# Moving the LayerNorm apply from the Pool engine to ScalarE, with new statistics steps and a new interleaving of norms, query products and transposes

A Trainium2 kernel in raw Bass, reviewed for correctness before it was run.

## The reference

~~~python
import numpy as np
import jax
import jax.numpy as jnp
def _softmax(x, axis=-1):
    return jax.nn.softmax(x, axis=axis)
def _gelu(x):
    return jax.nn.gelu(x, approximate=True)
def _silu(x):
    return jax.nn.silu(x)
def _sigmoid(x):
    return jax.nn.sigmoid(x)
def _layernorm(x, axis=-1, eps=1e-05):
    m = jnp.mean(x, axis=axis, keepdims=True)
    v = jnp.var(x, axis=axis, keepdims=True)
    return (x - m) / jnp.sqrt(v + eps)
def _scatter_add(tgt, idx, src, axis=0):
    return tgt.at[idx].add(src)
def _segment_sum(src, seg, n):
    return jax.ops.segment_sum(src, seg, n)
kernel_name = 'mk_flamingo_gated_d1_seqx_r2_40905b'
def setup_inputs(seed: int=0):
    np.random.seed(seed)
    _w = jnp.asarray
    def _rec_inputs():
        import jax
        import jax.numpy as jnp
        _rk = jax.random.key(seed)
        x = -0.0002928 + 1 * jax.random.normal(jax.random.fold_in(_rk, 1), (4, 2048, 512), jnp.float32)
        _lenS = 2048 - jax.random.randint(jax.random.fold_in(_rk, 7), (4,), 0, max(1, 2048 // 4) + 1, jnp.int32)
        _lenS2 = 154 - jax.random.randint(jax.random.fold_in(_rk, 8), (4,), 0, max(1, 154 // 4) + 1, jnp.int32)
        _ctx_1024P = jax.random.normal(jax.random.fold_in(_rk, 11), (4, 16, 512), jnp.float32)
        _ctx_1024c = jax.random.dirichlet(jax.random.fold_in(_rk, 511), 0.3 * jnp.ones((16,), jnp.float32), (4, 154))
        _ctx_1024t = jnp.einsum('bsk,bkd->bsd', _ctx_1024c, _ctx_1024P)
        _ctx_1024t = _ctx_1024t * jax.lax.rsqrt(jnp.mean(jnp.square(_ctx_1024t)) + 1e-12) * 0.953939
        ctx_1024 = 4.13588e-05 + 0.999923 * (_ctx_1024t + 0.3 * jax.random.normal(jax.random.fold_in(_rk, 611), (4, 154, 512), jnp.float32))
        _g = jax.random.normal(jax.random.fold_in(_rk, 9001), (2, 1), jnp.float32)
        _g = jnp.sign(_g) * jnp.maximum(jnp.abs(_g), 1.0) + (_g == 0) * 1.0
        g_xattn = _g[0]
        g_ffn = _g[1]
        return (x, ctx_1024, g_xattn, g_ffn)
    x, ctx_1024, g_xattn, g_ffn = _rec_inputs()
    def _L0_xattn_setup():
        import jax, jax.numpy as jnp
        import numpy as np
        D_MODEL = 512
        N_HEADS = 16
        D_HEAD = D_MODEL // N_HEADS
        key = jax.random.key(seed)
        ks = jax.random.split(key, 6)
        query = jax.random.normal(ks[0], (2, 1024, D_MODEL), dtype=jnp.float32)
        context = jax.random.normal(ks[1], (2, 2048, D_MODEL), dtype=jnp.float32)
        s = 1.0 / np.sqrt(D_MODEL)
        Wq = jax.random.normal(ks[2], (D_MODEL, D_MODEL), dtype=jnp.float32) * s
        Wk = jax.random.normal(ks[3], (D_MODEL, D_MODEL), dtype=jnp.float32) * s
        Wv = jax.random.normal(ks[4], (D_MODEL, D_MODEL), dtype=jnp.float32) * s
        Wo = jax.random.normal(ks[5], (D_MODEL, D_MODEL), dtype=jnp.float32) * s
        return {'query': query, 'context': context, 'Wq': Wq, 'Wk': Wk, 'Wv': Wv, 'Wo': Wo}
    _L0_xattn_all = _L0_xattn_setup()
    _L0_xattn_in = {k: v for k, v in _L0_xattn_all.items() if k in ('Wq', 'Wk', 'Wv', 'Wo')}
    del _L0_xattn_all
    def _L0_ffn_setup():
        import jax, jax.numpy as jnp
        import numpy as np
        DIM = 512
        def _reference_tuple_inner(x, W_r, W_k, W_v, mu_r, mu_k):
            B, T, C = x.shape
            x_prev = jnp.concatenate([jnp.zeros((B, 1, C), x.dtype), x[:, :-1, :]], axis=1)
            xr = mu_r * x + (1.0 - mu_r) * x_prev
            xk = mu_k * x + (1.0 - mu_k) * x_prev
            r = jax.nn.sigmoid(jnp.einsum('btc,dc->btd', xr, W_r))
            k = jnp.einsum('btc,dc->btd', xk, W_k)
            k_act = jnp.square(jax.nn.relu(k))
            out = r * jnp.einsum('btc,dc->btd', k_act, W_v)
            new_state = x[:, -1, :]
            return (out, new_state)
        key = jax.random.key(seed)
        ks = jax.random.split(key, 6)
        B, T, C = (8, 1024, DIM)
        x = jax.random.normal(ks[0], (B, T, C), dtype=jnp.float32)
        s = 1.0 / np.sqrt(C)
        W_r = jax.random.uniform(ks[1], (C, C), jnp.float32, -s, s)
        W_k = jax.random.uniform(ks[2], (C, C), jnp.float32, -s, s)
        W_v = jax.random.uniform(ks[3], (C, C), jnp.float32, -s, s)
        mu_r = jax.random.uniform(ks[4], (C,), jnp.float32)
        mu_k = jax.random.uniform(ks[5], (C,), jnp.float32)
        return {'x': x, 'W_r': W_r, 'W_k': W_k, 'W_v': W_v, 'mu_r': mu_r, 'mu_k': mu_k}
    _L0_ffn_all = _L0_ffn_setup()
    _L0_ffn_in = {k: v for k, v in _L0_ffn_all.items() if k in ('W_r', 'W_k', 'W_v', 'mu_r', 'mu_k')}
    del _L0_ffn_all
    return {'x': x, 'ctx_1024': ctx_1024, 'g_xattn': g_xattn, 'g_ffn': g_ffn, 'L0_xattn_Wq': _L0_xattn_in['Wq'], 'L0_xattn_Wk': _L0_xattn_in['Wk'], 'L0_xattn_Wv': _L0_xattn_in['Wv'], 'L0_xattn_Wo': _L0_xattn_in['Wo'], 'L0_ffn_W_r': _L0_ffn_in['W_r'], 'L0_ffn_W_k': _L0_ffn_in['W_k'], 'L0_ffn_W_v': _L0_ffn_in['W_v'], 'L0_ffn_mu_r': _L0_ffn_in['mu_r'], 'L0_ffn_mu_k': _L0_ffn_in['mu_k']}
def reference(x, ctx_1024, g_xattn, g_ffn, L0_xattn_Wq, L0_xattn_Wk, L0_xattn_Wv, L0_xattn_Wo, L0_ffn_W_r, L0_ffn_W_k, L0_ffn_W_v, L0_ffn_mu_r, L0_ffn_mu_k):
    import jax
    import jax.numpy as jnp
    def _L0_xattn_ref(query, context, Wq, Wk, Wv, Wo):
        import jax, jax.numpy as jnp
        import numpy as np
        D_MODEL = 512
        N_HEADS = 16
        D_HEAD = D_MODEL // N_HEADS
        B, T_q, D = query.shape
        T_c = context.shape[1]
        Q = (query @ Wq.T).reshape(B, T_q, N_HEADS, D_HEAD)
        K = (context @ Wk.T).reshape(B, T_c, N_HEADS, D_HEAD)
        V = (context @ Wv.T).reshape(B, T_c, N_HEADS, D_HEAD)
        scale = jnp.sqrt(jnp.asarray(D_HEAD, dtype=query.dtype))
        scores = jnp.einsum('bqhd,bkhd->bhqk', Q, K) / scale
        attn = jax.nn.softmax(scores, axis=-1)
        out = jnp.einsum('bhqk,bkhd->bqhd', attn, V).reshape(B, T_q, D)
        return out @ Wo.T
    def _L0_ffn_ref(x, W_r, W_k, W_v, mu_r, mu_k):
        import jax, jax.numpy as jnp
        import numpy as np
        DIM = 512
        def _reference_tuple_inner(x, W_r, W_k, W_v, mu_r, mu_k):
            B, T, C = x.shape
            x_prev = jnp.concatenate([jnp.zeros((B, 1, C), x.dtype), x[:, :-1, :]], axis=1)
            xr = mu_r * x + (1.0 - mu_r) * x_prev
            xk = mu_k * x + (1.0 - mu_k) * x_prev
            r = jax.nn.sigmoid(jnp.einsum('btc,dc->btd', xr, W_r))
            k = jnp.einsum('btc,dc->btd', xk, W_k)
            k_act = jnp.square(jax.nn.relu(k))
            out = r * jnp.einsum('btc,dc->btd', k_act, W_v)
            new_state = x[:, -1, :]
            return (out, new_state)
        return _reference_tuple_inner(x, W_r, W_k, W_v, mu_r, mu_k)[0]
    x = x + jnp.tanh(g_xattn[0]) * _L0_xattn_ref(_layernorm(x, axis=-1), ctx_1024, L0_xattn_Wq, L0_xattn_Wk, L0_xattn_Wv, L0_xattn_Wo)
    x = x + jnp.tanh(g_ffn[0]) * _L0_ffn_ref(_layernorm(x, axis=-1), L0_ffn_W_r, L0_ffn_W_k, L0_ffn_W_v, L0_ffn_mu_r, L0_ffn_mu_k)
    return x
_drawn_inputs = setup_inputs
def setup_inputs(seed=0):
    import zlib
    import numpy as np
    out = dict(_drawn_inputs(seed))
    spreads = {}
    factors = {'L0_ffn_W_r': 3.328, 'L0_ffn_mu_r': 7.489}
    for name, (base, spread) in spreads.items():
        noise = np.random.default_rng([zlib.crc32(name.encode()), seed]).standard_normal(out[name].shape)
        drawn = base * np.exp(spread * noise) if base else spread * noise
        out[name] = jnp.asarray(drawn.astype(out[name].dtype))
    for name, factor in factors.items():
        out[name] = (out[name] * factor).astype(out[name].dtype)
    return out
~~~

## The kernel before

This version passed the check below.

Parts that the change does not touch are left out, as marked.

~~~python
from contextlib import ExitStack
import concourse.bass as bass
from concourse import mybir
F32 = mybir.dt.float32
F32R = mybir.dt.float32r
F16 = mybir.dt.float16
ALU = mybir.AluOpType
ACT = mybir.ActivationFunctionType
AX = mybir.AxisListType
HI, LO = 0, 1
PRODUCTS = ((HI, HI), (HI, LO), (LO, HI))
def flamingo_block(nc, x, ctx_tokens, g_xattn, g_ffn, Wq, Wk, Wv, Wo, W_r, W_k, W_v, mu_r, mu_k, out):
    B, T, D = x.shape
    S = ctx_tokens.shape[1]
    H = 16
    DH = D // H
    P = 128
    C = D // P
    G = H // 4
    N = 512
    TT = N // P
    BLOCKS = B * T // N
    PER_BATCH = T // N
    TAIL = 32
    OVER = P + TAIL - S
    SCALE = float(DH) ** -0.5
    EPS = 1e-5
    assert D == C * P == 512 and DH == 32 and C == G == TT and P < S <= P + TAIL and T % N == 0
    x_tiles = x.rearrange("b (n t p) d -> (b n) t p d", t=TT, p=P)
    out_tiles = out.rearrange("b (n t p) d -> (b n) t p d", t=TT, p=P)
    k_scratch = nc.dram_tensor("k_scratch", [B, P, 2, G, 2 * P], F32, kind="Internal").ap()
    v_scratch = nc.dram_tensor("v_scratch", [B, P, 2, D], F16, kind="Internal").ap()
    vt_scratch = nc.dram_tensor("vt_scratch", [B, TAIL, 2, D], F16, kind="Internal").ap()
    with ExitStack() as ctx:
        def sb(name, shape, dt):
            return ctx.enter_context(nc.sbuf_tensor(name, shape, dt))
        def psum(name):
            return ctx.enter_context(nc.psum_tensor(name, [P, 512], F32))
        def sem(name):
            return ctx.enter_context(nc.semaphore(name))
# ... lines 41 to 50 left out
        ones_tail = sb("ones_tail", [P, 4, DH], F16)
        xa = sb("xa", [P, 3, D], F32)
        x1 = sb("x1", [P, TT, D], F32)
        ring = sb("ring", [P, 6 * N], F32)
        tmp = sb("tmp", [P, 2, N], F32)
# ... lines 56 to 61 left out
        mask = sb("mask", [P, 1], F32)
        minus_half = sb("minus_half", [P, 1], F32)
        flag = sb("flag", [P, BLOCKS], F32)
        carry = sb("carry", [P, C], F32)
        mu = sb("mu", [P, 2, C], F32)
        gate = sb("gate", [P, 4], F32)
        gate_tanh = sb("gate_tanh", [P, 2], F32)
        stats = sb("stats", [P, 2, TT, 6], F32)
        mv = sb("mv", [P, 2, TT, 2], F32)
        nm = sb("nm", [P, 2, TT], F32)
        ve = sb("ve", [P, 2, TT], F32)
        rstd = sb("rstd", [P, 2, TT], F32)
        p32 = ring[:, 0:N]
        pq = ring[:, N:6 * N].bitcast(F16).rearrange("p (c s n) -> p c s n", c=5, s=2)
        X2W = N + 1
        x2 = ring[:, 0:C * X2W].rearrange("p (c n) -> p c n", c=C)
        xk32, xr32 = ring[:, C * X2W:C * X2W + N], tmp[:, 1, :]
        s_bank = [psum(f"s_bank{n}") for n in range(3)]
        o_bank, d_bank = psum("o_bank"), psum("d_bank")
        g_bank = [psum(f"g_bank{n}") for n in range(3)]
        consts_ready = sem("consts_ready")
        chain = {n: sem(f"chain_{n}") for n in ("pool", "act")}
        small_loaded = sem("small_loaded")
        gates_ready = sem("gates_ready")
        nat_loaded = [sem("nat_loaded0"), sem("nat_loaded1")]
# ... lines 87 to 89 left out
        ctx_loaded = sem("ctx_loaded")
        ctx_transposed = sem("ctx_transposed")
        ctx_hi = sem("ctx_hi")
        ctx_lo = sem("ctx_lo")
        kv_done = sem("kv_done")
        kv_hi = sem("kv_hi")
        kv_lo = sem("kv_lo")
        kv_stored = sem("kv_stored")
        kv_loaded = sem("kv_loaded")
        xa_loaded = [sem(f"xa_loaded{t}") for t in range(TT)]
        x1_loaded = [sem(f"x1_loaded{t}") for t in range(TT)]
        out_stored = [sem(f"out_stored{t}") for t in range(TT)]
        bn_ready, aggr_ready, mean_ready, var_eps_ready, rstd_ready = (
            [sem(f"{n}{which}") for which in (1, 2)] for n in ("bn_ready", "aggr_ready", "mean_ready", "var_eps_ready", "rstd_ready"))
        dve_small = sem("dve_small")
        xn1_ready = sem("xn1_ready")
        xn2_ready = sem("xn2_ready")
        xT_done, xT_hi, xT_lo = sem("xT_done"), sem("xT_hi"), sem("xT_lo")
        q_done, q_hi, q_lo = sem("q_done"), sem("q_hi"), sem("q_lo")
        max_done = sem("max_done")
        reduced = sem("reduced")
        mm_ready, mT_done, mT_ready = sem("mm_ready"), sem("mT_done"), sem("mT_ready")
        scores_done = sem("scores_done")
        p_hi, p_full, p_lo = sem("p_hi"), sem("p_full"), sem("p_lo")
        av_done = sem("av_done")
        recip_ready, attn32_ready = sem("recip_ready"), sem("attn32_ready")
        attn_hi, attn_lo = sem("attn_hi"), sem("attn_lo")
        wo_done, x1_ready = sem("wo_done"), sem("x1_ready")
        x2_done, x2_ready = sem("x2_done"), sem("x2_ready")
        x2_first, carry_ready = sem("x2_first"), sem("carry_ready")
        diff_ready = sem("diff_ready")
# ... lines 121 to 124 left out
        XT_BANK, WO_BANK, Q_BANK = (0, 1, 2, 1), (0, 1, 2, 0), (2, 0, 1, 2)
        K_BANK, R_BANK, V_BANK = (0, 1, 2, 0), (1, 0, 2, 1), (2, 1, 0, 2)
        MAX_UNITS, SCORE_UNITS = TT * (G + 1), G * 5
        S_UNITS = MAX_UNITS + 1 + SCORE_UNITS + TT
        assert S_UNITS % 3 == 0
        KV_LOADS = 13
        weights = (("wk", Wk, buf1), ("wv", Wv, buf2), ("wq", Wq, WqT), ("wk2", W_k, WkT2), ("wr", W_r, WrT),
                   ("wv2", W_v, WvT2), ("wo", Wo, WoT))
        nat = (x1, ring[:, 0:C * D].rearrange("p (c n) -> p c n", c=C))
        block = ctx.enter_context(nc.Block())
        def later(eng, semaphore, value):
            if not isinstance(value, int) or value > 0:
                eng.wait_ge(semaphore, value)
        spare = {eng.engine: eng.alloc_register("spare") for eng in (nc.vector, nc.gpsimd)}
        def wait_apart(eng, semaphore, value):
            eng.wait_ge(semaphore, value)
            if not isinstance(value, int):
                eng.reg_mov(spare[eng.engine], 0)
        @block.sync
        def _(sp):
            for col, g in enumerate((g_xattn, g_ffn)):
                sp.dma_start(gate[:, col:col + 1], g.rearrange("(a n) -> a n", a=1).to_broadcast([P, 1])).then_inc(small_loaded, 16)
            for n, m in enumerate((mu_r, mu_k)):
                sp.dma_start(mu[:, n, :], m.rearrange("(c p) -> p c", p=P), allow_slow_non_contiguous=True).then_inc(small_loaded, 16)
            for n, (_, w, _) in enumerate(weights):
                if n >= 2:
                    sp.wait_ge(w_transposed, C * (n - 1))
                sp.dma_start(nat[n % 2][:, :, :], w.rearrange("(o p) i -> p o i", p=P)).then_inc(nat_loaded[n % 2], 16)
            with sp.Fori(0, B) as b:
                sp.wait_ge(ctx_transposed, b * 2)
                sp.dma_start(xa[:, 0, :], ctx_tokens[b, 0:P, :]).then_inc(ctx_loaded, 16)
                sp.dma_start(xa[:, 1, :], ctx_tokens[b, S - P:S, :]).then_inc(ctx_loaded, 16)
                sp.wait_ge(kv_lo, b * (G + 2) + G + 2)
                sp.wait_ge(kv_hi, b * (G + 2) + G + 2)
# ... lines 159 to 161 left out
            def load_xa(i, t):
                sp.dma_start(xa[:, t % 3, :], x_tiles[i, t]).then_inc(xa_loaded[t], 16)
            def load_x1(i, t):
                later(sp, out_stored[t], 16 * i)
                sp.dma_start(x1[:, t, :], x_tiles[i, t]).then_inc(x1_loaded[t], 16)
            def load_kv(i):
                later(sp, av_done, i * G)
# ... lines 169 to 175 left out
            def store_out(i, t):
                sp.wait_ge(out_ready, i * TT + t + 1)
                sp.dma_start(out_tiles[i, t], x1[:, t, :]).then_inc(out_stored[t], 16)
            sp.wait_ge(ctx_transposed, 2 * B)
            for t in range(3):
                load_xa(0, t)
            sp.wait_ge(kv_stored, 48 * B)
            load_kv(0)
            sp.wait_ge(xT_done, 1)
            load_xa(0, 3)
            def step(i, ffn, pre):
                if pre:
                    sp.wait_ge(xT_done, (i + 1) * TT)
                    load_xa(i + 1, 0)
                    for t in (1, 2):
                        later(sp, x2_done, (i - 1) * TT + t + 2)
                        load_xa(i + 1, t)
                for t in range(TT):
                    if t == TT - 1 and pre:
                        load_kv(i + 1)
                    if ffn:
                        store_out(i - 1, t)
                    load_x1(i, t)
                if pre:
                    sp.wait_ge(xT_done, (i + 1) * TT + 1)
                    load_xa(i + 1, 3)
            step(0, False, True)
# ... lines 203 to 207 left out
            for t in range(TT):
                sp.wait_ge(out_stored[t], 16 * BLOCKS)
        @block.gpsimd
        def _(pool):
            done = [0]
            def link(ins):
                done[0] += 1
                ins.then_inc(chain["pool"], 1)
                pool.wait_ge(chain["pool"], done[0])
            link(nc.gpsimd.memset(ident[:, :], 0.0))
            link(nc.gpsimd.affine_select(out=ident[:, :], in_=ident[:, :], compare_op=ALU.not_equal, fill=1.0,
                                         base=0, pattern=[[-1, P]], channel_multiplier=1))
            heads = th[:, :].rearrange("p (h s) -> p h s", h=H)
            link(nc.gpsimd.memset(heads, 0.0))
            link(nc.gpsimd.affine_select(out=heads, in_=heads, compare_op=ALU.not_equal, fill=-1.0,
                                         base=0, pattern=[[-1, H], [0, TAIL]], channel_multiplier=1))
            link(nc.gpsimd.memset(ones_main[:, :], 1.0))
            link(nc.gpsimd.memset(ones_tail[:, :, :], 1.0))
            link(nc.gpsimd.affine_select(out=ones_tail[:, :, :], in_=ones_tail[:, :, :], compare_op=ALU.is_ge, fill=0.0,
                                         base=-OVER, pattern=[[-DH, 4], [0, DH]], channel_multiplier=1))
            link(nc.gpsimd.affine_select(out=ones_tail[:, :, :], in_=ones_tail[:, :, :], compare_op=ALU.is_ge, fill=0.0,
                                         base=DH - 1, pattern=[[DH, 4], [0, DH]], channel_multiplier=-1))
            link(nc.gpsimd.memset(mask[:, :], 1.0))
            link(nc.gpsimd.affine_select(out=mask[:, :], in_=mask[:, :], compare_op=ALU.is_ge, fill=0.0,
                                         base=-(P - TAIL + OVER), pattern=[[0, 1]], channel_multiplier=1))
            link(nc.gpsimd.memset(minus_half[:, :], -0.5))
            link(nc.gpsimd.memset(flag[:, :], 1.0))
            link(nc.gpsimd.memset(flag[:, 0:BLOCKS:PER_BATCH], 0.0))
            link(nc.gpsimd.memset(carry[:, :], 0.0))
            link(nc.gpsimd.memset(mm[:, :, :], 0.0))
            link(nc.gpsimd.memset(k_pad[:].bitcast(F32), 0.0))
            link(nc.gpsimd.memset(k_tail[:].bitcast(F32), 0.0))
            nc.gpsimd.memset(v_tail[:, :, :, :, :], 0.0).then_inc(consts_ready, 1)
            def norm(which, i, t, src, dst, ready):
                n = i * TT + t + 1
                wait_apart(pool, mean_ready[which], n)
                nc.gpsimd.tensor_scalar(ve[:, which, t:t + 1], mv[:, which, t, 1:2], EPS, 1.0, ALU.add, ALU.mult).then_inc(var_eps_ready[which], 1)
                pool.wait_ge(var_eps_ready[which], n)
                nc.gpsimd.tensor_tensor(rstd[:, which, t:t + 1], ve[:, which, t:t + 1], minus_half[:, :], ALU.pow).then_inc(rstd_ready[which], 1)
                wait_apart(pool, rstd_ready[which], n)
                nc.gpsimd.tensor_scalar(dst, src, nm[:, which, t:t + 1], rstd[:, which, t:t + 1], ALU.add, ALU.mult).then_inc(ready, 1)
            def norm1(i, t):
                norm(0, i, t, xa[:, t % 3, :], xa[:, t % 3, :], xn1_ready)
            def norm2(i, t, pre):
                if t >= 2:
                    pool.wait_ge(x2_done, i * TT + t - 1)
                elif pre:
                    pool.wait_ge(xT_done, (i + 1) * TT + t + 2)
                norm(1, i, t, x1[:, t, :], xa[:, 1 + t % 2, :], xn2_ready)
            def mix(i):
                pool.wait_ge(x2_ready, i * TT + TT)
                pool.wait_ge(x2_first, i + 1)
                later(pool, out_ready, i * TT)
                for c in range(C):
                    if c >= 1:
                        pool.wait_ge(xr_mixed, i * C + c)
                    nc.gpsimd.tensor_tensor(th[:, :], x2[:, c, 1:N + 1], x2[:, c, 0:N], ALU.subtract).then_inc(diff_ready, 1)
                    pool.wait_ge(xr_hi, i * C + c + 1)
                    nc.gpsimd.tensor_tensor(buf2[:, LO, c, :], xr32, buf2[:, HI, c, :].bitcast(F32), ALU.subtract).then_inc(xr_lo, 1)
            def k2_low(i, c):
                pool.wait_ge(k2_hi, i * C + c + 1)
                nc.gpsimd.tensor_tensor(buf1[:, LO, c, :], tmp[:, c % 2, :], buf1[:, HI, c, :].bitcast(F32), ALU.subtract).then_inc(k2_lo, 1)
            def attn_low(i, g):
                pool.wait_ge(attn_hi, i * G + g + 1)
                nc.gpsimd.tensor_tensor(buf3[:, LO, g, :], tmp[:, 1, :], buf3[:, HI, g, :].bitcast(F32), ALU.subtract).then_inc(attn_lo, 1)
            for t in range(TT):
                norm1(0, t)
            def step(i, ffn, pre):
                if ffn:
                    for c in range(C):
                        k2_low(i - 1, c)
                if pre:
                    for t in range(3):
                        norm1(i + 1, t)
                for g in range(G):
                    attn_low(i, g)
                if pre:
                    norm1(i + 1, 3)
                for t in range(TT):
                    norm2(i, t, pre)
                mix(i)
            step(0, False, True)
            with pool.Fori(1, BLOCKS - 1) as i:
                step(i, True, True)
            step(BLOCKS - 1, True, False)
            for c in range(C):
                k2_low(BLOCKS - 1, c)
        @block.scalar
        def _(act):
            act.wait_ge(small_loaded, 64)
            nc.scalar.activation(gate_tanh[:, 0:2], gate[:, 0:2], ACT.Tanh).then_inc(gates_ready, 1)
            def high(dst, src, done):
                nc.scalar.activation(dst, src, ACT.Copy).then_inc(done, 1)
            for n, (_, _, wT) in enumerate(weights):
                for c in range(C):
# ... lines 303 to 305 left out
            with act.Fori(0, B) as b:
                for m in range(2):
                    act.wait_ge(ctx_transposed, 2 * b + m + 1)
                    act.wait_ge(kv_done, b * (G + 2))
                    high(buf3[:, HI, :, P * m:P * m + P], g_bank[m][:, :].rearrange("p (c n) -> p c n", c=C), ctx_hi)
                for g in range(G):
                    act.wait_ge(kv_done, b * (G + 2) + g + 1)
                    act.wait_ge(kv_stored, 48 * b)
                    high(buf4[:, HI, g, 0:2 * P], s_bank[g % 3][:, 0:2 * P], kv_hi)
                act.wait_ge(kv_done, b * (G + 2) + G + 1)
                high(tmp[:, 0, 0:D // 2].bitcast(F16), s_bank[1][:, :], kv_hi)
                act.wait_ge(kv_done, b * (G + 2) + G + 2)
                nc.scalar.activation(tmp[P - TAIL:P, 1, 0:D // 2].bitcast(F16), s_bank[2][P - TAIL:P, :], ACT.Copy,
                                     scale=mask[P - TAIL:P, :]).then_inc(kv_hi, 1)
            def xT_high(i, t):
                act.wait_ge(xT_done, i * TT + t + 1)
                high(buf1[:, HI, :, P * t:P * t + P], g_bank[XT_BANK[t]][:, :].rearrange("p (c n) -> p c n", c=C), xT_hi)
            def q_high(i, g):
                act.wait_ge(q_done, i * G + g + 1)
                high(buf4[:, HI, g, :], g_bank[Q_BANK[g]][:, :], q_hi)
            def k_square(i, c):
                act.wait_ge(k_done, i * C + c + 1)
                if c >= 2:
                    act.wait_ge(k2_lo, i * C + c - 1)
                else:
                    act.wait_ge(xr_lo, (i + 1) * C)
                nc.scalar.activation(tmp[:, c % 2, :], g_bank[K_BANK[c]][:, :], ACT.Relu).then_inc(relu_ready, 1)
# ... lines 333 to 336 left out
            def exps(i, g):
                for n in range(5):
# ... lines 339 to 341 left out
                    if n == 0:
# ... lines 343 to 345 left out
                        later(act, av_done, i * G + g)
                    nc.scalar.activation(pq[:, n, HI, :], bank[:, :], ACT.Exp, scale=SCALE).then_inc(p_hi, 1)
                    if n or g:
                        act.wait_ge(p_lo, u)
                    nc.scalar.activation(p32, bank[:, :], ACT.Exp, scale=SCALE).then_inc(p_full, 1)
            def tanh_r(i, t):
                act.wait_ge(r_done, i * TT + t + 1)
                if t:
                    act.wait_ge(out_ready, i * TT + t)
                else:
                    act.wait_ge(xr_mixed, (i + 1) * C)
                nc.scalar.activation(th[:, :], g_bank[R_BANK[t]][:, :], ACT.Tanh, scale=0.5).then_inc(th_ready, 1)
            def attn_high(i, g):
                act.wait_ge(attn32_ready, i * G + g + 1)
                high(buf3[:, HI, g, :], tmp[:, 1, :], attn_hi)
            def x2_copy(i, t):
                act.wait_ge(x2_done, i * TT + t + 1)
                act.wait_ge(p_lo, (i + 1) * 5 * G)
                act.wait_ge(av_done, (i + 1) * G)
                nc.scalar.activation(x2[:, :, 1 + P * t:1 + P * t + P],
                                     s_bank[(MAX_UNITS + 1 + SCORE_UNITS + t) % 3][:, :].rearrange("p (c n) -> p c n", c=C),
                                     ACT.Copy).then_inc(x2_ready, 1)
            def mix_high(i):
                for c in range(C):
                    act.wait_ge(xk_mixed, i * C + c + 1)
                    high(buf3[:, HI, c, :], xk32, xk_hi)
                    act.wait_ge(xr_mixed, i * C + c + 1)
                    high(buf2[:, HI, c, :], xr32, xr_hi)
            def mT_copy(i):
                act.wait_ge(mT_done, i + 1)
                high(mT[:, :], s_bank[MAX_UNITS % 3][:, :], mT_ready)
            act.wait_ge(kv_stored, 48 * B)
            for t in range(TT):
                xT_high(0, t)
            for g in range(G):
                q_high(0, g)
            def step(i, ffn, pre):
                if ffn:
                    for c in range(C):
                        k_square(i - 1, c)
                mT_copy(i)
                for g in range(G):
                    exps(i, g)
                    if ffn:
                        tanh_r(i - 1, g)
                    if g:
                        attn_high(i, g - 1)
                attn_high(i, G - 1)
                if pre:
                    for t in range(TT):
                        xT_high(i + 1, t)
                    for g in range(G):
                        q_high(i + 1, g)
                for t in range(TT):
                    x2_copy(i, t)
                mix_high(i)
            step(0, False, True)
            with act.Fori(1, BLOCKS - 1) as i:
                step(i, True, True)
            step(BLOCKS - 1, True, False)
            for c in range(C):
                k_square(BLOCKS - 1, c)
            for t in range(TT):
                tanh_r(BLOCKS - 1, t)
        @block.vector
        def _(dve):
            def low(dst, src, hi, done):
                nc.vector.tensor_tensor(dst, src, hi.bitcast(F32), ALU.subtract).then_inc(done, 1)
            dve.wait_ge(consts_ready, 1)
            nc.vector.tensor_copy(negsel[:, :, :].rearrange("p h s -> p (h s)"), th[:, :]).then_inc(dve_small, 1)
            dve.wait_ge(gates_ready, 1)
            nc.vector.tensor_scalar(gate[:, 2:3], gate_tanh[:, 0:1], 1.0, None, ALU.mult).then_inc(dve_small, 1)
            nc.vector.tensor_scalar(gate[:, 3:4], gate_tanh[:, 1:2], 0.5, None, ALU.mult).then_inc(dve_small, 1)
            dve.wait_ge(dve_small, 3)
            for n, (_, _, wT) in enumerate(weights):
# ... lines 421 to 424 left out
            with dve.Fori(0, B) as b:
# ... lines 426 to 430 left out
                    dve.wait_ge(kv_hi, b * (G + 2) + g + 1)
                    low(buf4[:, LO, g, 0:2 * P], s_bank[g % 3][:, 0:2 * P], buf4[:, HI, g, 0:2 * P], kv_lo)
                dve.wait_ge(kv_hi, b * (G + 2) + G + 1)
                nc.vector.tensor_tensor(tmp[:, 0, D // 2:D].bitcast(F16), s_bank[1][:, :], tmp[:, 0, 0:D // 2].bitcast(F16),
                                        ALU.subtract).then_inc(kv_lo, 1)
                dve.wait_ge(kv_hi, b * (G + 2) + G + 2)
                tail = slice(P - TAIL, P)
                nc.vector.scalar_tensor_tensor(tmp[tail, 1, D // 2:D].bitcast(F16), s_bank[2][tail, :], mask[tail, :],
                                               tmp[tail, 1, 0:D // 2].bitcast(F16), ALU.mult, ALU.subtract).then_inc(kv_lo, 1)
            def moments(which, i, t, src):
                n = i * TT + t + 1
                nc.vector.bn_stats(stats[:, which, t, :], src).then_inc(bn_ready[which], 1)
                wait_apart(dve, bn_ready[which], n)
                nc.vector.bn_aggr(mv[:, which, t, :], stats[:, which, t, :]).then_inc(aggr_ready[which], 1)
                dve.wait_ge(aggr_ready[which], n)
                nc.vector.tensor_scalar(nm[:, which, t:t + 1], mv[:, which, t, 0:1], -1.0, None, ALU.mult).then_inc(mean_ready[which], 1)
            def moments1(i, t):
                dve.wait_ge(xa_loaded[t], 16 * (i + 1))
                moments(0, i, t, xa[:, t % 3, :])
            def xT_low(i, t):
                dve.wait_ge(xT_hi, i * TT + t + 1)
                cols = slice(P * t, P * t + P)
                src = g_bank[XT_BANK[t]][:, :].rearrange("p (c n) -> p c n", c=C)
                nc.vector.tensor_tensor(buf1[:, LO, :, cols], src, buf1[:, HI, :, cols].bitcast(F32), ALU.subtract).then_inc(xT_lo, 1)
            def q_low(i, g):
                dve.wait_ge(q_hi, i * G + g + 1)
                low(buf4[:, LO, g, :], g_bank[Q_BANK[g]][:, :], buf4[:, HI, g, :], q_lo)
            def reduce_max(i):
                later(dve, mT_done, i)
                for t in range(TT):
                    for g in range(G + 1):
# ... lines 462 to 464 left out
                        if g < G:
                            nc.vector.reduce_max(mm[:, t, 4 * g:4 * g + 4], bank[:, :].rearrange("p (h s) -> p h s", h=4), AX.X).then_inc(reduced, 1)
                        else:
                            nc.vector.reduce_max(mx[:, t, :], bank[:, :].rearrange("p (h s) -> p h s", h=H), AX.X).then_inc(reduced, 1)
                dve.wait_ge(reduced, (i + 1) * MAX_UNITS)
                nc.vector.tensor_tensor(mm[:, :, 0:H], mm[:, :, 0:H], mx[:, :, :], ALU.max).then_inc(mm_ready, 1)
            def p_low(i, g):
                for n in range(5):
                    dve.wait_ge(p_full, i * 5 * G + 5 * g + n + 1)
                    nc.vector.tensor_tensor(pq[:, n, LO, :], p32, pq[:, n, HI, :], ALU.subtract).then_inc(p_lo, 1)
            def attend(i, g):
                dve.wait_ge(av_done, i * G + g + 1)
                if g:
                    dve.wait_ge(attn32_ready, i * G + g)
                    dve.wait_ge(attn_lo, i * G + g)
                nc.vector.reciprocal(tmp[:, 0, :], d_bank[:, :]).then_inc(recip_ready, 1)
                dve.wait_ge(recip_ready, i * G + g + 1)
                nc.vector.tensor_tensor(tmp[:, 1, :], o_bank[:, :], tmp[:, 0, :], ALU.mult).then_inc(attn32_ready, 1)
            def output(i, t):
                dve.wait_ge(th_ready, i * TT + t + 1)
                dve.wait_ge(v_done, i * TT + t + 1)
                nc.vector.scalar_tensor_tensor(th[:, :], th[:, :], 1.0, g_bank[V_BANK[t]][:, :], ALU.add, ALU.mult).then_inc(u_ready, 1)
                dve.wait_ge(u_ready, i * TT + t + 1)
                nc.vector.scalar_tensor_tensor(x1[:, t, :], th[:, :], gate[:, 3:4], x1[:, t, :], ALU.mult, ALU.add).then_inc(out_ready, 1)
            def residual(i, t):
                dve.wait_ge(x1_loaded[t], 16 * (i + 1))
                dve.wait_ge(wo_done, i * TT + t + 1)
                nc.vector.scalar_tensor_tensor(x1[:, t, :], g_bank[WO_BANK[t]][:, :], gate[:, 2:3], x1[:, t, :], ALU.mult, ALU.add).then_inc(x1_ready, 1)
                dve.wait_ge(x1_ready, i * TT + t + 1)
                moments(1, i, t, x1[:, t, :])
            def first_column(i):
                dve.wait_ge(av_done, (i + 1) * G)
                dve.wait_ge(p_lo, (i + 1) * 5 * G)
                later(dve, carry_ready, i)
                nc.vector.tensor_scalar(x2[:, :, 0], carry[:, :], flag[:, bass.ds(i, 1)], None, ALU.mult).then_inc(x2_first, 1)
            def keep_carry(i):
                dve.wait_ge(x2_ready, (i + 1) * TT)
                dve.wait_ge(x2_first, i + 1)
                nc.vector.tensor_copy(carry[:, :], x2[:, :, N]).then_inc(carry_ready, 1)
            def mix(i):
                for c in range(C):
                    dve.wait_ge(diff_ready, i * C + c + 1)
                    if c:
                        dve.wait_ge(xk_hi, i * C + c)
                        dve.wait_ge(xk_lo, i * C + c)
                    nc.vector.scalar_tensor_tensor(xk32, th[:, :], mu[:, 1, c:c + 1], x2[:, c, 0:N], ALU.mult, ALU.add).then_inc(xk_mixed, 1)
                    if c:
                        dve.wait_ge(xr_lo, i * C + c)
                    else:
                        dve.wait_ge(attn_lo, (i + 1) * G)
                    nc.vector.scalar_tensor_tensor(xr32, th[:, :], mu[:, 0, c:c + 1], x2[:, c, 0:N], ALU.mult, ALU.add).then_inc(xr_mixed, 1)
                    dve.wait_ge(xk_hi, i * C + c + 1)
                    low(buf3[:, LO, c, :], xk32, buf3[:, HI, c, :], xk_lo)
# ... lines 518 to 525 left out
            for g in range(G):
                q_low(0, g)
            def step(i, ffn, pre):
                reduce_max(i)
                if pre:
                    for t in range(3):
                        moments1(i + 1, t)
                if ffn:
                    dve.wait_ge(k2_lo, i * C)
                for g in range(G):
                    p_low(i, g)
                    if g and ffn:
                        output(i - 1, g - 1)
                    attend(i, g)
                if ffn:
                    output(i - 1, TT - 1)
                if pre:
                    for t in range(3):
                        xT_low(i + 1, t)
# ... lines 545 to 562 left out
        def _(pe):
            def product(dst, stationary, moving, chunks, order=PRODUCTS):
                last = (len(order) - 1, chunks - 1)
                for n, (s, m) in enumerate(order):
                    for c in range(chunks):
                        ins = nc.tensor.matmul(dst, stationary(s, c), moving(m, c), start=(n, c) == (0, 0), stop=(n, c) == last)
                return ins
            def transposed(dst, tiles):
                for n, tile in enumerate(tiles):
                    ins = nc.tensor.transpose(dst[:, P * n:P * n + P], tile, ident[:, :])
# ... lines 573 to 584 left out
            with pe.Fori(0, B) as b:
                pe.wait_ge(ctx_loaded, 32 * b + 32)
                pe.wait_ge(ctx_lo, 2 * b)
                for m in range(2):
                    transposed(g_bank[m], [xa[:, m, cols(c)] for c in range(C)]).then_inc(ctx_transposed, 1)
                pe.wait_ge(ctx_lo, 2 * b + 2)
                pe.wait_ge(kv_lo, (G + 2) * b)
# ... lines 592 to 600 left out
            def xT(i, t):
                pe.wait_ge(xn1_ready, i * TT + t + 1)
                transposed(g_bank[XT_BANK[t]], [xa[:, t % 3, cols(c)] for c in range(C)]).then_inc(xT_done, 1)
            def query(i, g):
                if g == 0:
# ... lines 606 to 626 left out
            def scores(i, g):
                for n in range(5):
# ... lines 629 to 634 left out
                    if n < 4:
                        keys = [k_pad[:, s, g, n, :] for s in (HI, LO)]
                        shift = negsel[:, 4 * g + n, 0:1].to_broadcast([P, P])
                    else:
                        keys = [k_tail[:, s, g, :, :].rearrange("p j s -> p (j s)") for s in (HI, LO)]
                        shift = negsel[:, 4 * g:4 * g + 4, :].rearrange("p h s -> p (h s)")
# ... lines 641 to 645 left out
            def values(i, g):
                pe.wait_ge(p_lo, i * SCORE_UNITS + 5 * g + 5)
                later(pe, attn32_ready, i * G + g)
                for n in range(2):
                    for k, (s, q) in enumerate(PRODUCTS):
                        for j in range(4):
                            v = v_main[:, s, DH * (4 * g + j):DH * (4 * g + j + 1)] if n == 0 else v_tail[:, s, g, j, :]
                            nc.tensor.matmul(o_bank[DH * j:DH * j + DH, :], v, pq[:, 4 if n else j, q, :],
                                             start=(n, k) == (0, 0), stop=(n, k) == (1, 2))
                for n in range(2):
                    for q in (HI, LO):
                        for j in range(4):
                            one = ones_main[:, :] if n == 0 else ones_tail[:, j, :]
                            ins = nc.tensor.matmul(d_bank[DH * j:DH * j + DH, :], one, pq[:, 4 if n else j, q, :],
                                                   start=(n, q) == (0, HI), stop=(n, q) == (1, LO))
                ins.then_inc(av_done, 1)
            def project(i, t):
                if t == 0:
                    pe.wait_ge(attn_lo, (i + 1) * G)
                product(g_bank[WO_BANK[t]][:, :], lambda s, c: buf3[:, s, c, cols(t)], lambda m, c: WoT[:, m, c, :], C).then_inc(wo_done, 1)
            def x2_transposed(i, t):
                pe.wait_ge(xn2_ready, i * TT + t + 1)
                if t < 3:
                    pe.wait_ge(p_full, i * SCORE_UNITS + SCORE_UNITS - 2 + t)
                else:
                    pe.wait_ge(x2_ready, i * TT + 1)
                transposed(s_bank[(MAX_UNITS + 1 + SCORE_UNITS + t) % 3], [xa[:, 1 + t % 2, cols(c)] for c in range(C)]).then_inc(x2_done, 1)
            def ffn_k(i, c):
                if c == 0:
# ... lines 675 to 696 left out
            def step(i, ffn, pre):
# ... lines 698 to 704 left out
                for g in range(G):
# ... lines 706 to 709 left out
                    if ffn:
                        ffn_v(i - 1, g)
                if pre:
                    for t in range(3):
                        if ffn:
                            pe.wait_ge(*((u_ready, i * TT - 1), (th_ready, i * TT), (u_ready, i * TT))[t])
                        xT(i + 1, t)
                else:
                    pe.wait_ge(u_ready, i * TT)
                for t in range(TT):
                    if t < 3 and pre:
                        pe.wait_ge(xT_lo, (i + 1) * TT + t + 1)
                    if t == 3:
                        pe.wait_ge(x1_ready, i * TT + 1)
                    project(i, t)
                if pre:
                    pe.wait_ge(x1_ready, i * TT + 2)
                    xT(i + 1, 3)
                    for g in range(G):
                        pe.wait_ge(*((x1_ready, i * TT + 3), (x1_ready, i * TT + 4), (xT_lo, (i + 2) * TT), (q_lo, (i + 1) * G + 1))[g])
                        query(i + 1, g)
                for t in range(TT):
                    x2_transposed(i, t)
            step(0, False, True)
            with pe.Fori(1, BLOCKS - 1) as i:
                step(i, True, True)
            step(BLOCKS - 1, True, False)
            pe.wait_ge(x1_ready, BLOCKS * TT)
            for c in range(C):
                ffn_k(BLOCKS - 1, c)
            for t in range(TT):
                ffn_r(BLOCKS - 1, t)
                ffn_v(BLOCKS - 1, t)
NAMES = ("x", "ctx_1024", "g_xattn", "g_ffn", "L0_xattn_Wq", "L0_xattn_Wk", "L0_xattn_Wv", "L0_xattn_Wo",
         "L0_ffn_W_r", "L0_ffn_W_k", "L0_ffn_W_v", "L0_ffn_mu_r", "L0_ffn_mu_k")
def kernel(**inputs):
# ... lines 746 to 750 left out
    for name in NAMES:
        a = np.ascontiguousarray(inputs[name])
        arrays[f"in_{name}"] = a
        args.append(nc.dram_tensor(f"in_{name}", a.shape, mybir.dt.from_np(a.dtype), kind="ExternalInput").ap())
    out = nc.dram_tensor("out_0", arrays["in_x"].shape, F32, kind="ExternalOutput").ap()
# ... lines 756 to 758 left out
~~~

## The change

The change takes both full-width LayerNorm applies off GpSimd and runs them on ScalarE as one `ACT.Identity` with a per-partition `scale=rstd` and `bias=nb`. GpSimd keeps only [P, 1] work: `ve = var + eps`, `rstd = ve ** -0.5`, `nb = nm * rstd`. VectorE forms the negated mean from the two half means in `stats`, which puts a useful instruction between `bn_stats` and `bn_aggr`, so the `wait_apart` register move goes away. ScalarE and TensorE are re-ordered so that the second norm and its transposes interleave with the next block's query products.

~~~diff
--- before.py
+++ after.py
@@ -70,8 +70,10 @@
         mv = sb("mv", [P, 2, TT, 2], F32)
         nm = sb("nm", [P, 2, TT], F32)
         ve = sb("ve", [P, 2, TT], F32)
         rstd = sb("rstd", [P, 2, TT], F32)
+        nb = sb("nb", [P, 2, TT], F32)
+        eps = sb("eps", [P, 1], F32)
         p32 = ring[:, 0:N]
         pq = ring[:, N:6 * N].bitcast(F16).rearrange("p (c s n) -> p c s n", c=5, s=2)
         X2W = N + 1
         x2 = ring[:, 0:C * X2W].rearrange("p (c n) -> p c n", c=C)
@@ -98,10 +100,11 @@
         kv_loaded = sem("kv_loaded")
         xa_loaded = [sem(f"xa_loaded{t}") for t in range(TT)]
         x1_loaded = [sem(f"x1_loaded{t}") for t in range(TT)]
         out_stored = [sem(f"out_stored{t}") for t in range(TT)]
-        bn_ready, aggr_ready, mean_ready, var_eps_ready, rstd_ready = (
-            [sem(f"{n}{which}") for which in (1, 2)] for n in ("bn_ready", "aggr_ready", "mean_ready", "var_eps_ready", "rstd_ready"))
+        bn_ready, sum_ready, aggr_ready, mean_ready, var_eps_ready, rstd_ready, norm_ready = (
+            [sem(f"{n}{which}") for which in (1, 2)]
+            for n in ("bn_ready", "sum_ready", "aggr_ready", "mean_ready", "var_eps_ready", "rstd_ready", "norm_ready"))
         dve_small = sem("dve_small")
         xn1_ready = sem("xn1_ready")
         xn2_ready = sem("xn2_ready")
         xT_done, xT_hi, xT_lo = sem("xT_done"), sem("xT_hi"), sem("xT_lo")
@@ -134,13 +137,8 @@
         block = ctx.enter_context(nc.Block())
         def later(eng, semaphore, value):
             if not isinstance(value, int) or value > 0:
                 eng.wait_ge(semaphore, value)
-        spare = {eng.engine: eng.alloc_register("spare") for eng in (nc.vector, nc.gpsimd)}
-        def wait_apart(eng, semaphore, value):
-            eng.wait_ge(semaphore, value)
-            if not isinstance(value, int):
-                eng.reg_mov(spare[eng.engine], 0)
         @block.sync
         def _(sp):
             for col, g in enumerate((g_xattn, g_ffn)):
                 sp.dma_start(gate[:, col:col + 1], g.rearrange("(a n) -> a n", a=1).to_broadcast([P, 1])).then_inc(small_loaded, 16)
@@ -230,31 +228,24 @@
             link(nc.gpsimd.memset(mask[:, :], 1.0))
             link(nc.gpsimd.affine_select(out=mask[:, :], in_=mask[:, :], compare_op=ALU.is_ge, fill=0.0,
                                          base=-(P - TAIL + OVER), pattern=[[0, 1]], channel_multiplier=1))
             link(nc.gpsimd.memset(minus_half[:, :], -0.5))
+            link(nc.gpsimd.memset(eps[:, :], EPS))
             link(nc.gpsimd.memset(flag[:, :], 1.0))
             link(nc.gpsimd.memset(flag[:, 0:BLOCKS:PER_BATCH], 0.0))
             link(nc.gpsimd.memset(carry[:, :], 0.0))
             link(nc.gpsimd.memset(mm[:, :, :], 0.0))
             link(nc.gpsimd.memset(k_pad[:].bitcast(F32), 0.0))
             link(nc.gpsimd.memset(k_tail[:].bitcast(F32), 0.0))
             nc.gpsimd.memset(v_tail[:, :, :, :, :], 0.0).then_inc(consts_ready, 1)
-            def norm(which, i, t, src, dst, ready):
+            def norm(which, i, t):
                 n = i * TT + t + 1
-                wait_apart(pool, mean_ready[which], n)
-                nc.gpsimd.tensor_scalar(ve[:, which, t:t + 1], mv[:, which, t, 1:2], EPS, 1.0, ALU.add, ALU.mult).then_inc(var_eps_ready[which], 1)
+                pool.wait_ge(mean_ready[which], n)
+                nc.gpsimd.tensor_tensor(ve[:, which, t:t + 1], mv[:, which, t, 1:2], eps[:, :], ALU.add).then_inc(var_eps_ready[which], 1)
                 pool.wait_ge(var_eps_ready[which], n)
                 nc.gpsimd.tensor_tensor(rstd[:, which, t:t + 1], ve[:, which, t:t + 1], minus_half[:, :], ALU.pow).then_inc(rstd_ready[which], 1)
-                wait_apart(pool, rstd_ready[which], n)
-                nc.gpsimd.tensor_scalar(dst, src, nm[:, which, t:t + 1], rstd[:, which, t:t + 1], ALU.add, ALU.mult).then_inc(ready, 1)
-            def norm1(i, t):
-                norm(0, i, t, xa[:, t % 3, :], xa[:, t % 3, :], xn1_ready)
-            def norm2(i, t, pre):
-                if t >= 2:
-                    pool.wait_ge(x2_done, i * TT + t - 1)
-                elif pre:
-                    pool.wait_ge(xT_done, (i + 1) * TT + t + 2)
-                norm(1, i, t, x1[:, t, :], xa[:, 1 + t % 2, :], xn2_ready)
+                pool.wait_ge(rstd_ready[which], n)
+                nc.gpsimd.tensor_tensor(nb[:, which, t:t + 1], nm[:, which, t:t + 1], rstd[:, which, t:t + 1], ALU.mult).then_inc(norm_ready[which], 1)
             def mix(i):
                 pool.wait_ge(x2_ready, i * TT + TT)
                 pool.wait_ge(x2_first, i + 1)
                 later(pool, out_ready, i * TT)
@@ -270,22 +261,22 @@
             def attn_low(i, g):
                 pool.wait_ge(attn_hi, i * G + g + 1)
                 nc.gpsimd.tensor_tensor(buf3[:, LO, g, :], tmp[:, 1, :], buf3[:, HI, g, :].bitcast(F32), ALU.subtract).then_inc(attn_lo, 1)
             for t in range(TT):
-                norm1(0, t)
+                norm(0, 0, t)
             def step(i, ffn, pre):
                 if ffn:
                     for c in range(C):
                         k2_low(i - 1, c)
                 if pre:
                     for t in range(3):
-                        norm1(i + 1, t)
+                        norm(0, i + 1, t)
                 for g in range(G):
                     attn_low(i, g)
-                if pre:
-                    norm1(i + 1, 3)
                 for t in range(TT):
-                    norm2(i, t, pre)
+                    norm(1, i, t)
+                    if t == 1 and pre:
+                        norm(0, i + 1, 3)
                 mix(i)
             step(0, False, True)
             with pool.Fori(1, BLOCKS - 1) as i:
                 step(i, True, True)
@@ -316,8 +307,20 @@
                 high(tmp[:, 0, 0:D // 2].bitcast(F16), s_bank[1][:, :], kv_hi)
                 act.wait_ge(kv_done, b * (G + 2) + G + 2)
                 nc.scalar.activation(tmp[P - TAIL:P, 1, 0:D // 2].bitcast(F16), s_bank[2][P - TAIL:P, :], ACT.Copy,
                                      scale=mask[P - TAIL:P, :]).then_inc(kv_hi, 1)
+            def norm1(i, t):
+                act.wait_ge(norm_ready[0], i * TT + t + 1)
+                nc.scalar.activation(xa[:, t % 3, :], xa[:, t % 3, :], ACT.Identity, bias=nb[:, 0, t:t + 1],
+                                     scale=rstd[:, 0, t:t + 1]).then_inc(xn1_ready, 1)
+            def norm2(i, t, pre):
+                if t >= 2:
+                    act.wait_ge(x2_done, i * TT + t - 1)
+                elif pre:
+                    act.wait_ge(xT_done, (i + 1) * TT + t + 2)
+                act.wait_ge(norm_ready[1], i * TT + t + 1)
+                nc.scalar.activation(xa[:, 1 + t % 2, :], x1[:, t, :], ACT.Identity, bias=nb[:, 1, t:t + 1],
+                                     scale=rstd[:, 1, t:t + 1]).then_inc(xn2_ready, 1)
             def xT_high(i, t):
                 act.wait_ge(xT_done, i * TT + t + 1)
                 high(buf1[:, HI, :, P * t:P * t + P], g_bank[XT_BANK[t]][:, :].rearrange("p (c n) -> p c n", c=C), xT_hi)
             def q_high(i, g):
@@ -374,10 +377,14 @@
             def mT_copy(i):
                 act.wait_ge(mT_done, i + 1)
                 high(mT[:, :], s_bank[MAX_UNITS % 3][:, :], mT_ready)
             act.wait_ge(kv_stored, 48 * B)
-            for t in range(TT):
+            for t in range(3):
+                norm1(0, t)
+            for t in range(3):
                 xT_high(0, t)
+            norm1(0, 3)
+            xT_high(0, 3)
             for g in range(G):
                 q_high(0, g)
             def step(i, ffn, pre):
                 if ffn:
@@ -389,16 +396,25 @@
                     if ffn:
                         tanh_r(i - 1, g)
                     if g:
                         attn_high(i, g - 1)
+                    if g < 3 and pre:
+                        norm1(i + 1, g)
                 attn_high(i, G - 1)
                 if pre:
-                    for t in range(TT):
+                    for t in range(3):
                         xT_high(i + 1, t)
-                    for g in range(G):
-                        q_high(i + 1, g)
+                norm2(i, 0, pre)
+                norm2(i, 1, pre)
+                if pre:
+                    norm1(i + 1, 3)
+                    xT_high(i + 1, 3)
                 for t in range(TT):
+                    if pre:
+                        q_high(i + 1, t)
                     x2_copy(i, t)
+                    if t < 2:
+                        norm2(i, t + 2, pre)
                 mix_high(i)
             step(0, False, True)
             with act.Fori(1, BLOCKS - 1) as i:
                 step(i, True, True)
@@ -439,12 +455,14 @@
                                                tmp[tail, 1, 0:D // 2].bitcast(F16), ALU.mult, ALU.subtract).then_inc(kv_lo, 1)
             def moments(which, i, t, src):
                 n = i * TT + t + 1
                 nc.vector.bn_stats(stats[:, which, t, :], src).then_inc(bn_ready[which], 1)
-                wait_apart(dve, bn_ready[which], n)
+                dve.wait_ge(bn_ready[which], n)
+                nc.vector.tensor_tensor(nm[:, which, t:t + 1], stats[:, which, t, 1:2], stats[:, which, t, 4:5], ALU.add).then_inc(sum_ready[which], 1)
                 nc.vector.bn_aggr(mv[:, which, t, :], stats[:, which, t, :]).then_inc(aggr_ready[which], 1)
                 dve.wait_ge(aggr_ready[which], n)
-                nc.vector.tensor_scalar(nm[:, which, t:t + 1], mv[:, which, t, 0:1], -1.0, None, ALU.mult).then_inc(mean_ready[which], 1)
+                dve.wait_ge(sum_ready[which], n)
+                nc.vector.tensor_scalar(nm[:, which, t:t + 1], nm[:, which, t:t + 1], -0.5, None, ALU.mult).then_inc(mean_ready[which], 1)
             def moments1(i, t):
                 dve.wait_ge(xa_loaded[t], 16 * (i + 1))
                 moments(0, i, t, xa[:, t % 3, :])
             def xT_low(i, t):
@@ -727,10 +745,12 @@
                     xT(i + 1, 3)
                     for g in range(G):
                         pe.wait_ge(*((x1_ready, i * TT + 3), (x1_ready, i * TT + 4), (xT_lo, (i + 2) * TT), (q_lo, (i + 1) * G + 1))[g])
                         query(i + 1, g)
-                for t in range(TT):
-                    x2_transposed(i, t)
+                        x2_transposed(i, g)
+                else:
+                    for t in range(TT):
+                        x2_transposed(i, t)
             step(0, False, True)
             with pe.Fori(1, BLOCKS - 1) as i:
                 step(i, True, True)
             step(BLOCKS - 1, True, False)
~~~

## The check

The check is the build for the chip, then a run in the instruction-level simulator with its race detector on. The run must end, and the outputs must be finite and agree with the reference within bounds. The ways it can end:

A. it passes
B. a data race: two accesses to the same memory (SBUF, PSUM or DRAM) that nothing orders, a PSUM bank conflict among them
C. a semaphore race: a wait that different increments can meet, or an increment or clear that is not ordered with a wait and can change what the wait sees
D. deadlock or hang: instructions wait on each other for ever, whether the build finds the cycle, the simulator stops, or the run times out
E. NaN or inf turns up in an output or on the way
F. wrong values: finite, but they differ from the reference by more than the check allows
G. a read of memory that was never written or still holds another tile's data, or an access out of bounds
H. the build refuses the kernel: no space, an operand or instruction that the hardware rules do not allow, or a check of the builder such as low-precision accumulation
I. the chip stops the program with an error

## The review, before the run

**Deadlock (main risk).** In a middle step the orders are:
- ScalarE after `exps`: `xT_high` 0–2, `norm2` 0, `norm2` 1, `norm1(i+1,3)`, `xT_high` 3, q0, copy0, `norm2` 2, q1, copy1, `norm2` 3, q2, copy2, q3, copy3.
- TensorE: project 0–3, `xT(i+1,3)`, then query g and `x2_transposed` g in turn.
- Pool: second norm 0, second norm 1, first norm 3 of i+1, second norms 2 and 3.

Each cross edge closes:
- `norm2` 0 and 1 wait for `xT_done` (i+1)*4+2 and +3. TensorE reaches these before any project.
- `xT(i+1,3)` needs `norm1(i+1,3)`. That needs Pool to pass two second norms, hence residuals 0 and 1, hence only projects 0 and 1.
- Query 0 needs `x1_ready` i*4+3 and presumably `xT_lo`. Both come from VectorE without later ScalarE work.
- `x2_transposed` 2 needs `norm2` 2, which waits for `x2_done` i*4+1, already given by transpose 0.
- `x2_transposed` 3 needs `x2_ready` i*4+1 from copy0.
- Query 3 needs `q_lo` (i+1)*4+1. The old order also needed that before `mix`, so VectorE's left-out order must allow it.

`norm1(i+1,g)` inside the score loop needs `moments1(i+1,0..2)`. VectorE runs those after `reduce_max(i)`, which `mT_copy(i)` already implies. Pool's earlier `k2_low` needs only `k_square`, at the head of the ScalarE step.

At the start, `load_xa(0,3)` waits for `xT_done` 1. That needs only `norm1(0,0)`, issued before `norm1(0,3)`. The last step (pre=False) alternates copies and norms without a cycle.

**xa slots.** Slot 0 is reloaded after `xT_done` (i+1)*4+1. `norm2` writes slots 1 and 2 after the transposes that read them, or after `x2_done` i*4+1 and +2. The DMA write reaches ScalarE through `xa_loaded`, `mean_ready`, `norm_ready`. Without pre, `norm2` 0 and 1 have no slot wait, but `norm_ready[1]` follows `wo_done`, and TensorE issues that product after the old readers. Safe.

**nm, rstd, nb, mv.** Pool's read of `nm` precedes `norm_ready`, ScalarE's norm, the transpose, and then the reload or next `wo_done` that lets VectorE write again. ScalarE's reads of `rstd` and `nb` sit on the same chain. `nb` waits for `rstd_ready`, so `norm_ready` covers both operands. Safe.

**VectorE statistics.** The sum and `bn_aggr` both read `stats` after `bn_ready`. The in-place `tensor_scalar` waits for `sum_ready` and `aggr_ready`. Safe.

**x1.** `norm2` reads it before `output` rewrites it. The path runs through `xn2_ready`, `x2_done`, `x2_ready` and the FFN to `th_ready`. Safe.

**PSUM.** `x2_transposed` 0–3 use s banks 2, 0, 1, 2, with waits at `p_full` 18, 19, 20 and then `x2_ready`. These match score units 17, 18, 19. Query products use the separate g banks with their old waits, so interleaving adds no shared bank.

**Counts.** `norm_ready`, `sum_ready`, `xn1_ready` and `xn2_ready` each have one incrementing engine and advance four per block, matching `i * TT + t + 1`. Four semaphores more stay below the 256 on the core, of which some are reserved.

**Numerics.** x*rstd − mean*rstd equals the old form up to fp32 rounding. For 512 columns the two halves have 256 elements each, so −0.5 times the sum is exact in form. This needs columns 1 and 4 of `stats` to be the two means, which is the layout `bn_aggr` would consume as two (count, mean, spread) triples.

**Build.** `eps` and `nb` add about 36 bytes per partition. My estimate is near 207.7 KiB; the Trainium skill (SBUF) gives about 208 usable. Removing `wait_apart` leaves `bn_aggr` without a wait of its own and takes `tensor_scalar` off Pool. The remaining register waits fall on kinds of instruction that already carried them, except an activation with both bias and scale as pointers. The Trainium skill (ScalarE: Activation LUTs) allows both as [128,1] operands.

Least trusted: the meaning of `stats[..., 1:2]` and `stats[..., 4:5]`, then the left-out VectorE order behind the ScalarE interleaving.

A 81%, B 4%, C 2%, D 4%, E 1%, F 4%, G 1%, H 3%, I 0%

Forecast: A

## The result

The version passed the check.

## An earlier try

An earlier version of this change deadlocked:

~~~text
DeadlockException: Deadlock detected!
simulate(): machine quiescent with 45 timeline(s) still parked — deadlock:
  core 0 I-1826: parked on SemWait { wait: SyncWait { sync_type: semaphore, id: 149, ant_name: Some("xT_hi"), wait_mode: sem_ge_imm, wait_value: Some(8), wait_reg: None }, receive_overhead_ns: 7 }
  core 0 I-1828: parked on DeviceAcquire { device: Engine { engine: DVE, component: WAIT_STAGE }, role: OTHER, parts: DeviceParts { mask: 65535, mode: 0 } }
  core 0 I-1830: parked on DeviceAcquire { device: Engine { engine: DVE, component: WAIT_STAGE }, role: OTHER, parts: DeviceParts { mask: 65535, mode: 0 } }
  core 0 I-1832: parked on DeviceAcquire { device: Engine { engine: DVE, component: WAIT_STAGE }, role: OTHER, parts: DeviceParts { mask: 65535, mode: 0 } }
  core 0 I-1834: parked on DeviceAcquire { device: Engine { engine: DVE, component: WAIT_STAGE }, role: OTHER, parts: DeviceParts { mask: 65535, mode: 0 } }
  core 0 I-1836: parked on DeviceAcquire { device: Engine { engine: DVE, component: WAIT_STAGE }, role: OTHER, parts: DeviceParts { mask: 65535, mode: 0 } }
[cut]
~~~

From that version to this one:

~~~diff
--- before.py
+++ after.py
@@ -397,28 +397,29 @@
                         tanh_r(i - 1, g)
                     if g:
                         attn_high(i, g - 1)
                     if g < 3 and pre:
                         norm1(i + 1, g)
                 attn_high(i, G - 1)
                 if pre:
                     for t in range(3):
                         xT_high(i + 1, t)
+                norm2(i, 0, pre)
+                norm2(i, 1, pre)
+                if pre:
+                    norm1(i + 1, 3)
+                    xT_high(i + 1, 3)
                 for t in range(TT):
-                    norm2(i, t, pre)
-                    if t == 1 and pre:
-                        norm1(i + 1, 3)
-                if pre:
-                    xT_high(i + 1, 3)
-                    for g in range(G):
-                        q_high(i + 1, g)
-                for t in range(TT):
+                    if pre:
+                        q_high(i + 1, t)
                     x2_copy(i, t)
+                    if t < 2:
+                        norm2(i, t + 2, pre)
                 mix_high(i)
             step(0, False, True)
             with act.Fori(1, BLOCKS - 1) as i:
                 step(i, True, True)
             step(BLOCKS - 1, True, False)
             for c in range(C):
                 k_square(BLOCKS - 1, c)
             for t in range(TT):
                 tanh_r(BLOCKS - 1, t)
@@ -739,20 +740,22 @@
                     if t == 3:
                         pe.wait_ge(x1_ready, i * TT + 1)
                     project(i, t)
                 if pre:
                     pe.wait_ge(x1_ready, i * TT + 2)
                     xT(i + 1, 3)
                     for g in range(G):
                         pe.wait_ge(*((x1_ready, i * TT + 3), (x1_ready, i * TT + 4), (xT_lo, (i + 2) * TT), (q_lo, (i + 1) * G + 1))[g])
                         query(i + 1, g)
-                for t in range(TT):
-                    x2_transposed(i, t)
+                        x2_transposed(i, g)
+                else:
+                    for t in range(TT):
+                        x2_transposed(i, t)
             step(0, False, True)
             with pe.Fori(1, BLOCKS - 1) as i:
                 step(i, True, True)
             step(BLOCKS - 1, True, False)
             pe.wait_ge(x1_ready, BLOCKS * TT)
             for c in range(C):
                 ffn_k(BLOCKS - 1, c)
             for t in range(TT):
                 ffn_r(BLOCKS - 1, t)
~~~

## Why

**The earlier try decides the main point.** It differs only in the order on ScalarE and TensorE. Its dump shows a wait on `xT_hi` for 8, and the next lines printed are instructions parked on DVE's `WAIT_STAGE`.

The visible VectorE wait on that semaphore is `dve.wait_ge(xT_hi, i * TT + t + 1)` in `xT_low`. With TT = 4, the value 8 is tile 3 of block 1. The producer for that tile is `xT_high(i + 1, 3)` in `step(0, False, True)`.

Code order in the earlier try:

- ScalarE issued `norm2(i, 2)` and `norm2(i, 3)` first, and `xT_high(i + 1, 3)` after them.
- TensorE issued all four `query(i + 1, g)` first, and `x2_transposed(i, 0)` after them.

Who waited for whom, for i = 0:

- `norm2(0, 2)` waits for `x2_done` ≥ 1, which `x2_transposed(0, 0)` raises.
- That transpose stands behind `query(1, 2)`, whose listed wait is `(xT_lo, (i + 2) * TT)`, so 8.
- The eighth `xT_lo` comes from `xT_low(1, 3)`, which waits for `xT_hi` ≥ 8.
- `xT_high(1, 3)` raises that, and it stands behind `norm2(0, 2)`.

The cycle is closed. In the version before the change the same `x2_done` wait stood on Pool, where no `xT_high` was queued behind it.

**What opens the cycle now.** ScalarE issues `norm2` 0 and 1, `norm1(i + 1, 3)` and `xT_high(i + 1, 3)` before anything that needs block i's `x2_done`. Neither of those two `norm2` calls waits for `x2_done`. TensorE issues `x2_transposed(i, g)` directly after each query.

From there the earlier pairs feed the later ones. Transpose 0 releases copy 0 and `norm2(i, 2)`. Transpose 1 releases copy 1 and `norm2(i, 3)`. Transpose 3 waits for `x2_ready` ≥ i*4+1, which copy 0 gives.

By the visible lines, the ScalarE move alone would also open this cycle: query 2's listed wait then leads back to `xT_high(i + 1, 3)`, and query 3's to `q_high(i + 1, 0)` through its `q_low`; both ScalarE instructions stand ahead of copy 0. That is not run. Whether the TensorE move alone would do so depends on the left-out waits of `query`, and is not run either.

**xa slots.** `norm2(i, 2)` overwrites slot 1 and `norm2(i, 3)` slot 2. Their waits, i*4+1 and i*4+2, name exactly the transposes that read those slots. In this order `x2_copy(i, 0)` and `x2_copy(i, 1)`, directly ahead of them on ScalarE, already wait for the same counts. In the earlier try no copy of the block stood ahead of them, so there these waits alone kept the slots safe.

**Small statistics.** Pool's `nb` follows `pool.wait_ge(rstd_ready[which], n)`, and ScalarE waits on `norm_ready`, so that one wait covers both `scale` and `bias`. A new `nm` for `which` = 0 follows `xa_loaded`. That load follows the transpose of the earlier normalised tile. For `which` = 1 it follows `wo_done`, and TensorE issues the earlier `x2_transposed` before that product.

**Numbers.** `-0.5` times the sum of `stats` columns 1 and 4 is the negated mean if those columns are the means of two equal parts. `bias=nb` with `scale=rstd` then gives (x − mean)·rstd. The outputs agreed within the bounds.

**Not settled.** The VectorE order in the left-out lines is known only through the pass. No run shows what removing `wait_apart` would do without the other changes. The dump is cut, so the ScalarE and TensorE ends of the cycle are read from the code, not from the tool.

## On a chip

The check says nothing about speed: by the Trainium skill (ScalarE: Activation LUTs), each moved norm is an ACTIVATE of 512 elements per partition with two [128,1] pointer operands, near 0.8 µs by its formula, now on the same queue as the exps. That page also lists identity among the fillers present in every table set, so no extra table switch is expected. Neither point was run on a chip.

## The review in hindsight

The forecast was right. What decided it was writing out the three engine orders, placing `norm1(i+1,3)`, `xT_high` 3 and q0 ahead of copy 0, and then closing the edges from `norm2` to `x2_done`.

One step was thin: "Query 0 needs `x1_ready` i*4+3 and presumably `xT_lo`. Both come from VectorE without later ScalarE work." The conclusion holds, but the edge from `xT_low` back to ScalarE through `dve.wait_ge(xT_hi, i * TT + t + 1)` was not written out. The visible wait `(xT_lo, (i + 2) * TT)` of query 2 was not listed either. These edges are part of the cycle traced above for the earlier order, and naming them would have shown why, with query 2 ahead of transpose 0 on TensorE, `xT_high(i + 1, 3)` must stand before `norm2(i, 2)`.

The review also rightly marked the left-out VectorE order and the meaning of the `stats` columns as least certain. The pass bears out both.

## What to carry to other kernels

When work moves from one engine to another, its waits move too, and they now hold back everything queued behind them on the new engine. For each moved wait, list the later instructions on that queue and ask whether the producer of the wait needs any of them, through however many engines. In the earlier try, a buffer-reuse wait placed ahead of `xT_high` on an in-order queue, with TensorE's queries still ahead of its transposes, was enough to stop the kernel, although every wait value was the same as in the version that passed.
